# A change to a kernel

A Trainium2 kernel in raw Bass. Each change is traced through the code before it is run; then its result is given, and at the end why.

## The inputs

The reference program's inputs, by name, type and shape:

~~~text
x: float32 [8, 512, 256]
cond_256: float32 [8, 64]
L0_cond_q_right: float32 [4, 64]
L0_cond_spectral_gate: float32 [1, 1, 1, 64]
L0_ffn_W_in: float32 [256, 256]
L0_ffn_b_in: float32 [256]
L0_ffn_W_gate: float32 [256, 8]
L0_ffn_b_gate: float32 [8]
L0_ffn_W1: float32 [8, 256, 1024]
L0_ffn_b1: float32 [8, 1024]
L0_ffn_W2: float32 [8, 1024, 256]
L0_ffn_b2: float32 [8, 256]
L0_ffn_W_out: float32 [256, 256]
L0_ffn_b_out: float32 [256]
~~~

## The kernel

This version passes the check below. Parts that the changes do not touch are left out, as marked.

~~~python
import concourse.bass as bass
from concourse import mybir
from contextlib import ExitStack
def moe_program(nc, x, cond, q_right, gate, W_in, b_in, W_gate, b_gate, W1, b1, W2, b2, W_out, b_out, out):
    f32, f16, bf16, i32 = mybir.dt.float32, mybir.dt.float16, mybir.dt.bfloat16, mybir.dt.int32
    ALU, ACT, AX = mybir.AluOpType, mybir.ActivationFunctionType, mybir.AxisListType
    P = 128
    N, D = x.shape
    E, _, F = W1.shape
    KD, KF = D // P, F // P
    NT = N // P
    K = 2
    TS = 256
    H = TS // P
    NTILE = (K * N + E * (TS - 1)) // TS
    NA = NTILE * H
    CH = D // 4
    NCOND = cond.shape[0]
    XG = 4
    NG = NT // XG
    NP = NT // 2
    LG = 2
    LQ4 = 4
    LT = NT // LG
    zbuf = nc.dram_tensor("z_by_token", (N, 2 * D), f16, kind="Internal").ap()
    ybuf = nc.dram_tensor("y_by_choice", (K * N + NTILE * TS, D), f32, kind="Internal").ap()
    ctx = ExitStack()
    with ctx:
        def sb(name, shape, dt):
            return ctx.enter_context(nc.sbuf_tensor(name, shape, dt))
        def sem(name):
            return ctx.enter_context(nc.semaphore(name))
        bank = [ctx.enter_context(nc.psum_tensor(f"bank{i}", [P, 512], f32)) for i in range(8)]
        FB = [bank[i] for i in (0, 1, 6, 7)]
        XB = [bank[i] for i in (2, 3)]
        YB = [bank[i] for i in (4, 5)]
        LB = [bank[i] for i in (6, 7)]
        LASTB = [bank[i] for i in (4, 3)]
        NB4 = bank[4]
        TB = [bank[i] for i in (2, 3)]
        ZB = [bank[i] for i in (0, 1, 4, 5)]
        w1s = sb("w1s", [P, E, 2, KD, F], f16)
        w2s = sb("w2s", [P, E, 2, KF, D], f16)
        ident = sb("ident", [P, P], f32)
        ident16 = sb("ident16", [P, P], f16)
        ones = sb("ones", [P, P], f32)
        ones16 = sb("ones16", [P, P], f16)
        ones3 = sb("ones3", [3, P], bf16)
        before = sb("before", [P, P], f16)
        mask = sb("mask", [P, CH], f32)
        iota_row = sb("iota_row", [P, P], f32)
        iota_e = sb("iota_e", [P, E], f32)
        t16 = sb("t16", [P, NT], f16)
        iota16 = sb("iota16", [P, P, 2], f16)
        widx = sb("widx", [P, K, 2], f32)
        dhalf = sb("dhalf", [P, 2 * K, NA], f32)
        dsum = sb("dsum", [P, NA], f32)
        pad_row = sb("pad_row", [P, NA], f32)
        scan_keep = sb("scan_keep", [P, E, NT], f32)
        qsrc = sb("qsrc", [P, 4 + NCOND + 1], f32)
        wgr = sb("wgr", [P, KD, E], f32)
        brow = sb("brow", [E * KF + KD, P], f32)
        bgr = sb("bgr", [1, E], f32)
        b2b = sb("b2b", [P, E, D], f32)
        boutb = sb("boutb", [P, D], f32)
        wout = sb("wout", [P, KD, D], f32)
        sgn = sb("sgn", [P, 6, 4], f32)
        lq = sb("lq", [P, 2, 4], f32)
        rq = sb("rq", [P, 4, 4], f32)
        coef = sb("coef", [P, 2, 4], f32)
        ctmp = sb("ctmp", [P, 2, 4, 4], f32)
        nrm = sb("nrm", [P, 9, 2], f32)
        qsq = sb("qsq", [P, 16], f32)
        wg = sb("wg", [P, KD, P // LQ4], f32)
        bT = sb("bT", [P, E * KF + KD], f32)
        bg = sb("bg", [P, E], f32)
        front1 = w1s[:, 1:E].bitcast(f32).rearrange("p e l k f -> p (e l k f)")
        front2 = w2s[:, 1:E].bitcast(f32).rearrange("p e l k f -> p (e l k f)")
        def cut1(at, n, pattern, **sizes):
            return front1[:, at:at + n].rearrange(pattern, **sizes)
        def cut2(at, n, pattern, **sizes):
            return front2[:, at:at + n].rearrange(pattern, **sizes)
# ... lines 83 to 94 left out
        TE = NT * E
# ... lines 96 to 145 left out
        RAW = KD * F
# ... lines 147 to 152 left out
        RG = (3 * KF + 2 * KD) * TS
        gx = region[:, RG:RG + 2 * H * D].bitcast(f16).rearrange("p (s h d) -> p s h d", s=2, h=H)
        ysb = region[:, RG + 2 * H * D:RG + 4 * H * D].rearrange("p (s h d) -> p s h d", s=2, h=H)
        RR = RG + 4 * H * D
# ... lines 157 to 161 left out
        CT = 2
        NS = NT // CT
        SF = CT * K * D
        fin1 = w1s[:, 1:E].bitcast(f32).rearrange("p e l k f -> p (e l k f)")
        fin2 = w2s[:, 1:E].bitcast(f32).rearrange("p e l k f -> p (e l k f)")
        NF1 = (E - 1) * KD * F // SF
        def pairs(i):
            at = fin1[:, i * SF:(i + 1) * SF] if i < NF1 else fin2[:, (i - NF1) * SF:(i - NF1 + 1) * SF]
            return at.rearrange("p (t k d) -> p t k d", t=CT, k=K)
        ztok, y1r = (fin2[:, (NS - NF1 + i) * SF:(NS - NF1 + i + 1) * SF].rearrange(
            "p (s t d) -> p s t d", s=2, t=CT) for i in range(2))
        zt = fin2[:, (NS - NF1 + 2) * SF:(NS - NF1 + 3) * SF].rearrange("p (s t k c) -> p s t k c", s=2, t=CT, k=KD)
        XC = NT // 4
        xres = [region[:, RR:RR + XC * D], region[:, RR + XC * D:RR + 2 * XC * D],
                w1s[:, 0].bitcast(f32).rearrange("p l k f -> p (l k f)"),
                w2s[:, 0].bitcast(f32).rearrange("p l k f -> p (l k f)")]
        def residual(i):
            c, q = divmod(i, XC // CT)
            return xres[c][:, q * CT * D:(q + 1) * CT * D].rearrange("p (t d) -> p t d", t=CT)
        s_q, s_win, s_small, s_late = sem("q_loaded"), sem("win_loaded"), sem("small_loaded"), sem("late_loaded")
        s_gt = sem("gate_loaded")
# ... lines 183 to 201 left out
        s_wg = sem("gate_copied")
        s_xtp = sem("x_transposed")
        s_xt = sem("xt_copied")
        s_lgp, s_lgc, s_lgt = sem("logits_product"), sem("logits_copied"), sem("logits_transposed")
        s_zpr, s_zc, s_zsq = sem("z_product"), sem("z_copied"), sem("z_squared")
        s_zst = [sem(f"z_stored{i}") for i in range(4)]
        s_ml = sem("logits_less_max")
        s_exp = sem("exp_ready")
        s_m = sem("choices_ready")
        s_rank = sem("ranks_product")
        s_ord = sem("expert_order_ready")
        s_oh = sem("column_onehots_ready")
        s_ohu = sem("row_onehots_ready")
        s_ohp = sem("onehots_multiplied")
        s_te = sem("tile_ranks_ready")
        s_idx = sem("slot_map_ready")
        s_zn = sem("z_norm_ready")
        s_zt1, s_zt2 = sem("z_norm_transposed"), sem("z_norm_top_ready")
        s_zm = sem("z_norm_max_product")
        s_sq1, s_sq2 = sem("w1_squared"), sem("w2_squared")
        s_sp, s_s = sem("norms_summed"), sem("powers_ready")
        s_wh, s_wl = sem("weights_high"), sem("weights_low")
        s_bsq = sem("b1_squared")
        s_xmx, s_xm1 = sem("x_max_ready"), sem("x_max_transposed")
        s_xm2, s_xm3 = sem("x_top_ready"), sem("x_top_spread")
        s_wsq = sem("weff_squared")
        s_sx = sem("z_scale_ready")
        s_zlo = sem("z_split")
        s_ho = sem("exponents_ready")
        s_tab = sem("tables_ready")
        s_rte = sem("shares_ready")
        s_g = [sem(f"rows_gathered{i}") for i in range(2)]
        s_xd = [sem(f"rows_turned{i}") for i in range(2)]
        s_f = [sem(f"first_rows_gathered{i}") for i in range(H)]
        s_r0p = sem("first_rows_transposed")
        s_r0h, s_r0l = sem("first_rows_high"), sem("first_rows_low")
        s_mp = sem("mid_product")
        s_mf = sem("mid_relu")
        s_mh, s_mq = sem("mid_high"), sem("mid_split")
        s_yp, s_ys = sem("y_product"), sem("y_ready")
        s_sc = [sem(f"rows_scattered{i}") for i in range(2)]
        s_yi = [sem(f"pairs_loaded{i}") for i in range(NS)]
        s_y1 = sem("first_choice_scaled")
        s_z = sem("choices_mixed")
        s_zp = sem("mix_transposed")
        s_zt = sem("mix_copied")
        s_op = sem("out_product")
        s_xb = sem("x_plus_bias")
        s_o = sem("out_ready")
        s_xf = [sem(f"residual_loaded{i}") for i in range(4)]
        s_st = sem("out_stored")
        block = ctx.enter_context(nc.Block())
        x_t = x.rearrange("(t p) d -> p t d", p=P)
        out_t = out.rearrange("(t p) d -> p t d", p=P)
        z_t = zbuf.rearrange("(t p) d -> p t d", p=P)
        y_t = ybuf[0:K * N, :].rearrange("(t p k) d -> p t k d", p=P, k=K)
        def quarter(j, i):
            if i < 2:
                return raw1[:, i, :], w1s[:, j, 0, i, :], w1s[:, j, 1, i, :], s12[:, j, 0:1].bitcast(f32)
            k = slice((i - 2) * KF // 2, (i - 1) * KF // 2)
            return tuple(a.rearrange("p k d -> p (k d)") for a in (raw2[:, k], w2s[:, j, 0, k], w2s[:, j, 1, k])
                         ) + (s12[:, j, 1:2].bitcast(f32),)
        def later(i, n):
            return not isinstance(i, int) or i >= n
        GT = NT * P * K // TS // E
        def tiles(eng, step):
            for a in range(GT):
                step(a, a % 2, 0, a)
            with eng.Fori(1, E - 1) as g:
                for t in range(GT):
                    step(g * GT + t, t % 2, g, t)
            for a in range((E - 1) * GT, NTILE):
                step(a, a % 2, a // GT, a % GT)
        def combine(step):
            for i in range(NS):
                step(i, i % 2)
        XB0 = 30
        def load_channels(eng, half):
            rows = slice(half * CH, (half + 1) * CH)
            with nc.allow_non_contiguous_dma(reason="a few hundred words, one per channel"):
                eng.dma_start(qsrc[rows, 4:4 + NCOND], cond.rearrange("c q -> q c")).then_inc(s_q, 16)
                eng.dma_start(qsrc[rows, 0:4], q_right.rearrange("c q -> q c")).then_inc(s_q, 16)
        def load_gate(eng, half):
            rows = slice(half * CH, (half + 1) * CH)
            with nc.allow_non_contiguous_dma(reason="one word per channel"):
                eng.dma_start(qsrc[rows, 4 + NCOND:5 + NCOND], gate.rearrange("c q -> q c")).then_inc(s_gt, 16)
        @block.sync
        def _(sp):
            load_channels(sp, 0)
            sp.dma_start(winr[:], W_in.rearrange("(k p) n -> p k n", p=P)).then_inc(s_win, 16)
            for g in range(NG):
                sp.dma_start(xin[:, g * XG:(g + 1) * XG], x_t[:, g * XG:(g + 1) * XG, :]).then_inc(s_x[g], 16)
            sp.dma_start(wout[:], W_out.rearrange("(k p) n -> p k n", p=P)).then_inc(s_late, 16)
            sp.dma_start(boutb[:], b_out.partition_broadcast(P)).then_inc(s_late, 16)
            def load_w1(j):
                e = sp.value_load(order_i[0:1, j:j + 1], min_val=0, max_val=E - 1)
                if j:
                    sp.wait_ge(s_wl, 4 * j - 2)
                sp.dma_start(raw1[:], W1[bass.ds(e, 1)].rearrange("e (k p) f -> p (e k) f", p=P)).then_inc(s_w1, 16)
            def load_w2(j):
                e = sp.value_load(order_i[0:1, j:j + 1], min_val=0, max_val=E - 1)
                if j:
                    sp.wait_ge(s_wl, 4 * j)
                sp.dma_start(raw2[:], W2[bass.ds(e, 1)].rearrange("e (k p) f -> p (e k) f", p=P)).then_inc(s_w2, 16)
                sp.dma_start(b2b[:, j, :], b2[bass.ds(e, 1), :].rearrange("e d -> (e d)").partition_broadcast(P)
                             ).then_inc(s_w2, 16)
            def turn(a):
                sp.wait_ge(s_g[a % 2], 16 * H * ((a + 1) // 2))
                if a >= 2:
                    sp.wait_ge(s_mp, 4 * (a - 1))
                for h in range(H):
                    sp.dma_start(xsr[:, a % 2, :, h * P:(h + 1) * P], gx[:, a % 2, h, :], transpose=True
                                 ).then_inc(s_xd[a % 2], 16)
            def load_residual():
                sp.wait_ge(s_wl, 4 * E)
                sp.wait_ge(s_yp, N // TS + 1)
                for c in range(4):
                    sp.dma_start(xres[c].rearrange("p (t d) -> p t d", t=XC), x_t[:, c * XC:(c + 1) * XC, :]
                                 ).then_inc(s_xf[c], 16)
            def store_z(i):
                sp.wait_ge(s_zlo, i + 1)
                sp.dma_start(z_t[:, 2 * i:2 * i + 2, :], zst[:, i % 4].rearrange("p t l d -> p t (l d)")
                             ).then_inc(s_zst[i % 4], 16)
            for i in range(2):
                store_z(i)
            sp.wait_ge(s_ord, 1)
            load_w1(0)
            load_w2(0)
            for i in range(2, NP):
                store_z(i)
            sp.wait_ge(s_f[H - 1], 16)
            load_w1(1)
            turn(1)
            load_w2(1)
            for a in range(NTILE):
                if a + 2 < NTILE:
                    turn(a + 2)
                j = a // GT + 2
                if a % GT == 1 and j < E:
                    load_w1(j)
                if a % GT == 2 and j < E:
                    load_w2(j)
                if a == XB0 - 3:
                    load_residual()
            sp.wait_ge(s_sc[0], 16 * H * ((NTILE + 1) // 2))
            sp.wait_ge(s_sc[1], 16 * H * (NTILE // 2))
            for i in range(NS):
                sp.dma_start(pairs(i), y_t[:, i * CT:(i + 1) * CT]).then_inc(s_yi[i], 16)
            sp.wait_ge(s_st, 16 * NS)
        @block.gpsimd
        def _(pool):
            chain = [0]
            def link(ins):
                chain[0] += 1
                ins.then_inc(s_pc, 1)
                pool.wait_ge(s_pc, chain[0])
            g = nc.gpsimd
            link(g.memset(ident[:], 0.0))
            g.affine_select(out=ident[:], in_=ident[:], compare_op=ALU.not_equal, fill=1.0, base=0,
                            pattern=[[-1, P]], channel_multiplier=1).then_inc(s_id, 1)
            pool.wait_ge(s_id, 1)
            link(g.memset(mask[:], 0.0))
            link(g.affine_select(out=mask[:], in_=mask[:], compare_op=ALU.not_equal, fill=1.0, base=0,
                                 pattern=[[-1, CH]], channel_multiplier=1))
            g.affine_select(out=mask[:], in_=mask[:], compare_op=ALU.not_equal, fill=1.0, base=-CH,
                            pattern=[[-1, CH]], channel_multiplier=1).then_inc(s_mask, 1)
            link(g.memset(before[:], -1.0))
            link(g.affine_select(out=before[:], in_=before[:], compare_op=ALU.is_ge, fill=0.0, base=0,
                                 pattern=[[-1, P]], channel_multiplier=1))
            g.tensor_copy(ident16[:], ident[:])
            g.memset(ones[:], 1.0)
            g.memset(ones16[:], 1.0)
            g.memset(ones3[:], 1.0)
            g.memset(wg[:], 0.0)
            g.iota(iota_row[:], [[1, P]], base=0, channel_multiplier=0, allow_small_or_imprecise_dtypes=True)
            g.iota(iota_e[:], [[1, E]], base=-E, channel_multiplier=0, allow_small_or_imprecise_dtypes=True)
            g.iota(t16[:], [[0, 2], [P, NT // 2]], base=1, channel_multiplier=1, allow_small_or_imprecise_dtypes=True)
            g.iota(iota16[:], [[1, P], [0, 2]], base=0, channel_multiplier=0, allow_small_or_imprecise_dtypes=True)
            g.iota(widx[:], [[1, K], [K * N // 2, 2]], base=0, channel_multiplier=0,
                   allow_small_or_imprecise_dtypes=True)
            g.iota(pad_row[:], [[P, NA]], base=K * N + 2, channel_multiplier=1,
                   allow_small_or_imprecise_dtypes=True)
            link(g.memset(scan_keep[:], 1.0))
            g.memset(scan_keep[:, :, 0:1], 0.0).then_inc(s_const, 1)
            pool.wait_ge(s_b3f, 16)
            for q in range(3):
                link(g.tensor_copy(b3r[:, q, :], b3f[:, q, :]))
                if q < 2:
                    link(g.tensor_tensor(b3f[:, q + 1, :], b3f[:, q, :], b3r[:, q, :], ALU.subtract))
            link(g.tensor_scalar(bpc[:, 0, :], b3r[:, 0, :], ident[0:3, 0:1], None, ALU.mult))
            for q in range(1, 3):
# ... lines 393 to 403 left out
                link(g.tensor_scalar(low, u, hbr[:, 1, j:j + 1], 0.0, ALU.subtract, ALU.max))
                link(g.tensor_scalar(k2, low, hbr[:, 2, j:j + 1], -1.0, ALU.subtract, ALU.mult))
                link(g.tensor_scalar(k3, h12[:, j, 0:1], k2, hzf[:, 1:2], ALU.add, ALU.add))
                link(g.tensor_scalar(k4, h12[:, j, 1:2], k2, 127.0 - 77.0, ALU.subtract, ALU.add))
                link(g.tensor_scalar(k5, k2, 127.0, None, ALU.add))
                link(g.tensor_scalar(cbits[:, :, 0, j:j + 1], kk[:, 3:6, j:j + 1], 1.0, 254.0, ALU.max, ALU.min))
                link(g.tensor_scalar(cbits[:, :, 1, j:j + 1], cbits[:, :, 0, j:j + 1], float(1 << 23), None,
                                     ALU.mult))
                g.tensor_tensor(b1p[:, j, :], bT[:, 0:E * KF].rearrange("p (e c) -> p e c", e=E)[
                    :, bass.ds(e, 1), :].rearrange("p e c -> p (e c)"),
                    cbits[:, 2, 1, j:j + 1].bitcast(f32).to_broadcast([P, KF]), ALU.mult).then_inc(s_tab, 1)
            def gather(a):
                for h in range(H):
                    at = src[:, 1, a * H + h:a * H + h + 1]
                    g.indirect_dma_start(out=gx[:, a % 2, h, :], out_offset=None, in_=zbuf,
                                         in_offset=bass.IndirectOffsetOnAxis(ap=at, axis=0)
                                         ).then_inc(s_g[a % 2] if a else s_f[h], 16)
            def scatter(a):
                for h in range(H):
                    pool.wait_ge(s_ys, a + 1 + h * (a == NTILE - 1))
                    at = dst[:, a * H + h:a * H + h + 1]
                    g.indirect_dma_start(out=ybuf, out_offset=bass.IndirectOffsetOnAxis(ap=at, axis=0),
                                         in_=ysb[:, a % 2, h, :], in_offset=None).then_inc(s_sc[a % 2], 16)
            pool.wait_ge(s_idx, 1)
            for q in range(4):
                pool.wait_ge(s_zst[q], 16 * (NT // 8))
            gather(0)
            pool.wait_ge(s_ho, 1)
            table(0)
            gather(1)
            for a in range(NTILE):
                if a + 2 < NTILE:
                    if a == 0:
                        pool.wait_ge(s_r0p, 1)
                    else:
                        pool.wait_ge(s_xd[a % 2], 16 * H * ((a + 1) // 2))
                    gather(a + 2)
                if a % GT == 2 and a // GT + 1 < E:
                    table(a // GT + 1)
                if a:
                    scatter(a - 1)
            scatter(NTILE - 1)
            for i in range(NS):
                pool.wait_ge(s_o, i + 1)
                pool.dma_start(out_t[:, i * CT:(i + 1) * CT, :], residual(i)).then_inc(s_st, 16)
        @block.scalar
        def _(act):
            s = nc.scalar
            load_channels(act, 1)
            act.dma_start(brow[0:E * KF, :], b1.rearrange("e (c p) -> (e c) p", p=P)).then_inc(s_brow, 16)
            act.dma_start(brow[E * KF:E * KF + KD, :], b_in.rearrange("(k p) -> k p", p=P)).then_inc(s_brow, 16)
            for half in range(2):
                load_gate(act, half)
            act.dma_start(wgr[:], W_gate.rearrange("(k p) n -> p k n", p=P)).then_inc(s_small, 16)
            act.dma_start(bgr[:], b_gate.rearrange("(a e) -> a e", a=1)).then_inc(s_small, 16)
            act.dma_start(b3f[:, 0, :], b_in.partition_broadcast(3)).then_inc(s_b3f, 16)
            act.wait_ge(s_n2, 1)
            s.activation(nrm[:, 1, :], nrm[:, 0, :], ACT.Sqrt).then_inc(s_root, 1)
            s.activation(nrm[:, 8, :], nrm[:, 0, :], ACT.Exp, scale=0.0)
            def copy_xt(i):
                act.wait_ge(s_xtp, i + 1)
                s.activation(xt_sb[:, i].rearrange("p t k c -> p (t k c)"), TB[i % 2][:], ACT.Copy
                             ).then_inc(s_xt, 1)
            def exp(g):
                act.wait_ge(s_ml, g + 1)
                t = slice(g * LT, (g + 1) * LT)
                s.activation(ex[:, t], dl[:, t], ACT.Exp).then_inc(s_exp, 1)
            def z_out(i):
                act.wait_ge(s_zpr, i + 1)
                if i >= 4:
                    act.wait_ge(s_zst[i % 4], 16 * (i // 4))
                s.activation(zst[:, i % 4, :, 0, :], ZB[i % 4][:].rearrange("p (t d) -> p t d", t=2), ACT.Copy,
                             scale=sx[:, 0:1].bitcast(f32)).then_inc(s_zc, 1)
            def z_squares(i):
                act.wait_ge(s_zc, i + 1)
                if i:
                    act.wait_ge(s_zsq, i)
                s.activation(zj[:].rearrange("p (t d) -> p t d", t=2), zst[:, i % 4, :, 0, :], ACT.Square,
                             accum_out=zss[:, i:i + 1]).then_inc(s_zsq, 1)
            def w1_squares(j):
                act.wait_ge(s_w1, 16 * (j + 1))
                s.activation(w1s[:, j, 0].rearrange("p k f -> p (k f)"), raw1.rearrange("p k f -> p (k f)"),
                             ACT.Square, accum_out=wss[:, 0:1]).then_inc(s_sq1, 1)
            def w2_squares(j):
                act.wait_ge(s_w2, 32 * (j + 1))
                s.activation(w2s[:, j, 0].rearrange("p k f -> p (k f)"), raw2.rearrange("p k f -> p (k f)"),
                             ACT.Square, accum_out=wss[:, 1:2]).then_inc(s_sq2, 1)
            def piece(j, i):
                act.wait_ge(s_s, j + 1)
                raw, high, _, scale = quarter(j, i)
                s.activation(high, raw, ACT.Copy, scale=scale).then_inc(s_wh, 1)
            def copy_logits(g):
                act.wait_ge(s_lgp, g + 1)
                s.activation(lgt[:, g], LB[g][:], ACT.Copy).then_inc(s_lgc, 1)
# ... lines 498 to 517 left out
                if i == 6:
                    w1_squares(0)
                if i == 8:
                    w2_squares(0)
                if 12 < i < 15:
                    piece(0, i - 13)
            for i in range(2, 4):
                piece(0, i)
            act.wait_ge(s_te, 1)
            act.wait_ge(s_ho, 1)
            act.wait_ge(s_r0p, 1)
            s.activation(xsr[:, 0, 0:KD].rearrange("p m t -> p (m t)"), XB[0][:].bitcast(f16)[:, 0:KD * TS], ACT.Copy
                         ).then_inc(s_r0h, 1)
            def tile(a, par, j):
                r = act.value_load(tile_e[0:1, a:a + 1], min_val=0, max_val=E - 1)
                if a % GT == 0 and j < E:
                    act.wait_ge(s_tab, j + 1)
                for b in range(4):
                    act.wait_ge(s_mp, a * 4 + (b + 1))
                    if a:
                        act.wait_ge(s_mq, a * 4 + (b - 3))
                    for c in range(2):
                        f = 2 * b + c
                        m = s.activation(midf[:, b, c * TS:(c + 1) * TS], FB[b][:, c * TS:(c + 1) * TS], ACT.Relu,
                                         bias=b1p[:, bass.ds(r, 1), f:f + 1].rearrange("p e c -> p (e c)"),
                                         scale=cbits[:, 0, 1, bass.ds(r, 1)].bitcast(f32))
                    m.then_inc(s_mf, 1)
                if j + 1 < E:
                    if a % GT == 0:
                        w1_squares(j + 1)
                        w2_squares(j + 1)
                    if 0 < a % GT < 3:
                        for i in range(2):
                            piece(j + 1, 2 * (a % GT - 1) + i)
            for a in range(NTILE):
                tile(a, a % 2, a // GT)
            def copy_mix(i, par):
                act.wait_ge(s_zp, i + 1)
                if i >= 2:
                    act.wait_ge(s_op, i - 1)
                s.activation(zt[:, par].rearrange("p t k c -> p (t k c)"), bank[par][:], ACT.Copy).then_inc(s_zt, 1)
            def scale_first(i, par):
                act.wait_ge(s_yi[i], 16)
                act.wait_ge(s_rte, 1)
                if i >= 2:
                    act.wait_ge(s_z, (i - 1) * CT)
                for t in range(CT):
                    s.activation(y1r[:, par, t, :], pairs(i)[:, t, 0, :], ACT.Copy,
                                 scale=route[:, 0, i * CT + t:i * CT + t + 1]).then_inc(s_y1, 1)
                if i >= 1:
                    copy_mix(i - 1, 1 - par)
            combine(scale_first)
            copy_mix(NS - 1, (NS - 1) % 2)
        @block.vector
        def _(dve):
            v = nc.vector
            chain = [0]
            def link(ins):
                chain[0] += 1
                ins.then_inc(s_dc, 1)
                dve.wait_ge(s_dc, chain[0])
            def bc(ap, shape):
                return ap.to_broadcast(shape)
            link(v.memset(sgn[:], 1.0))
            flat = sgn[:].rearrange("p r m -> p (r m)")
            for at, n in ((1, 3), (7, 1), (9, 1), (14, 1)):
                v.memset(flat[:, at:at + n], -1.0)
            for rows, at, n in ((slice(0, CH), 17, 3), (slice(0, CH), 23, 1), (slice(CH, P), 18, 1),
                                (slice(CH, P), 21, 1)):
                last = v.memset(flat[rows, at:at + n], -1.0)
            link(last)
            dve.wait_ge(s_q, 16 * 4)
            def row(first, rows, r):
                t = qsrc[rows, first:first + 4].rearrange("p (c d) -> p c d", d=2)
                return t[:, ::(-1 if r & 2 else 1), ::(-1 if r & 1 else 1)]
            for half in range(2):
                rows = slice(half * CH, (half + 1) * CH)
                for k in range(2):
                    v.tensor_copy(lq[rows, k, :].rearrange("p (c d) -> p c d", d=2), row(4, rows, 2 * k + half))
            for j in range(4):
                last = v.tensor_copy(rq[:, j, :].rearrange("p (c d) -> p c d", d=2), row(0, slice(0, P), j))
            last.then_inc(s_lr, 1)
            dve.wait_ge(s_lr, 1)
            v.tensor_tensor(rq[:], rq[:], sgn[:, 0:4, :], ALU.mult)
            link(v.tensor_tensor(lq[:], lq[:], sgn[:, 4:6, :], ALU.mult))
            link(v.tensor_tensor(ctmp[:], bc(lq[:].unsqueeze(2), [P, 2, 4, 4]), bc(rq[:].unsqueeze(1), [P, 2, 4, 4]),
                                 ALU.mult))
            link(v.tensor_reduce(coef[:], ctmp[:], AX.X, ALU.add))
            dve.wait_ge(s_mask, 1)
            v.tensor_tensor(rt.rearrange("p k (i c) -> p (k i) c", i=4), bc(mask[:].unsqueeze(1), [P, 8, CH]),
# ... lines 608 to 613 left out
            def x_max(g):
                dve.wait_ge(s_x[g], 16)
                v.tensor_reduce(xmax[:, g:g + 1], xin[:, g * XG:(g + 1) * XG].rearrange("p t d -> p (t d)"), AX.X,
                                ALU.max, apply_absolute_value=True).then_inc(s_xmx, 1)
# ... lines 618 to 646 left out
            def powers(j, at):
                dve.wait_ge(s_sp, j + 1)
                link(v.tensor_copy(wn[:, j], at))
                link(v.tensor_scalar(hw[:, j], wn[:, j].bitcast(i32), 24, None, ALU.logical_shift_right))
                link(v.tensor_scalar(hk[:, j], hw[:, j], -1.0, 204.0, ALU.mult, ALU.add))
                v.tensor_scalar(s12[:, j], hk[:, j], 23, None, ALU.logical_shift_left).then_inc(s_s, 1)
                dve.wait_ge(s_s, j + 1)
            def piece(j, i):
                raw, high, low, scale = quarter(j, i)
                dve.wait_ge(s_wh, 4 * j + i + 1)
                v.scalar_tensor_tensor(low, raw, scale, high, ALU.mult, ALU.subtract).then_inc(s_wl, 1)
            def x_top():
                dve.wait_ge(s_xm1, 1)
                v.tensor_reduce(xtop[:], bank[5][0:1, 0:P], AX.X, ALU.max).then_inc(s_xm2, 1)
            def z_scale():
                dve.wait_ge(s_xm3, 1)
                v.tensor_copy(sqo[:, 1:1 + E], bank[5][:, 256:256 + E])
                link(v.tensor_scalar(zbd[:, 0:1], bank[5][:, 192:193], 2.0 * D, None, ALU.mult))
                link(v.tensor_tensor(zbd[:, 1:2], zbd[:, 0:1], bank[5][:, 257 + E:258 + E], ALU.mult))
                link(v.scalar_tensor_tensor(zbd[:, 2:3], bank[5][:, 256 + E:257 + E], 2.0, zbd[:, 1:2], ALU.mult,
                                            ALU.add))
                link(v.tensor_scalar(hz[:], zbd[:, 2:3].bitcast(i32), 24, None, ALU.logical_shift_right))
                link(v.tensor_scalar(sx[:, 1:2], hz[:], -1.0, 204.0, ALU.mult, ALU.add))
                v.tensor_scalar(sx[:, 0:1], sx[:, 1:2], 23, None, ALU.logical_shift_left).then_inc(s_sx, 1)
                dve.wait_ge(s_sx, 1)
            def exponents():
                v.tensor_scalar(ho[:, 1:1 + E], sqo[:, 1:1 + E].bitcast(i32), 24, None, ALU.logical_shift_right)
                link(v.tensor_copy(hzf[:, 0:1], hz[:]))
                v.tensor_copy(hf[:, 1:1 + E], ho[:, 1:1 + E])
                v.tensor_scalar(hzf[:, 1:2], hzf[:, 0:1], 127.0 - 154.0, None, ALU.add)
                link(v.tensor_scalar(hzf[:, 2:3], hzf[:, 0:1], -77.0, None, ALU.add))
            def z_low(i):
                dve.wait_ge(s_zc, i + 1)
                for t in range(2):
                    last = v.scalar_tensor_tensor(zst[:, i % 4, t, 1, :], ZB[i % 4][:, t * D:(t + 1) * D],
                                                  sx[:, 0:1].bitcast(f32), zst[:, i % 4, t, 0, :], ALU.mult,
                                                  ALU.subtract)
                last.then_inc(s_zlo, 1)
# ... lines 685 to 689 left out
                def wide(i):
                    return bc(mx[:, i, t].unsqueeze(2), T3)
# ... lines 692 to 755 left out
            NB = NT // 2
# ... lines 757 to 807 left out
            def shares():
                link(v.tensor_scalar(mx[:, 3, :], mx[:, 2, :], 1.0, None, ALU.add))
                link(v.reciprocal(route[:, 0, :], mx[:, 3, :]))
                v.tensor_tensor(route[:, 1, :], route[:, 0, :], mx[:, 2, :], ALU.mult).then_inc(s_rte, 1)
            def y_out(a, par):
                r = dve.value_load(tile_e[0:1, a:a + 1], min_val=0, max_val=E - 1)
                dve.wait_ge(s_yp, a + 1)
                if a >= 2:
                    dve.wait_ge(s_sc[par], a // 2 * (16 * H))
                for h in range(H):
                    last = v.scalar_tensor_tensor(ysb[:, par, h, :], YB[par][:, h * D:(h + 1) * D],
                                                  cbits[:, 1, 1, bass.ds(r, 1)].bitcast(f32),
                                                  b2b[:, bass.ds(r, 1), :].rearrange("p e d -> p (e d)"),
                                                  ALU.mult, ALU.add)
                last.then_inc(s_ys, 1)
# ... lines 823 to 838 left out
            def add_bias(i):
                c, q = divmod(i, NS // 4)
                if q == 0:
                    dve.wait_ge(s_xf[c], 16)
                v.tensor_tensor(residual(i), residual(i), bc(boutb[:].unsqueeze(1), [P, CT, D]), ALU.add
                                ).then_inc(s_xb, 1)
            dve.wait_ge(s_te, 1)
            dve.wait_ge(s_r0p, 1)
            v.tensor_copy(xsr[:, 0, KD:2 * KD].rearrange("p m t -> p (m t)"), XB[1][:].bitcast(f16)[:, 0:KD * TS]
                          ).then_inc(s_r0l, 1)
            dve.wait_ge(s_tab, 1)
            dve.wait_ge(s_late, 16 * 2)
            for a in range(NTILE):
                tile(a, a % 2, a // GT)
                for i in range(2 * (a - XB0), 2 * (a - XB0) + 2):
                    if 0 <= i < NS:
                        add_bias(i)
            r = dve.value_load(tile_e[0:1, NTILE - 1:NTILE], min_val=0, max_val=E - 1)
            dve.wait_ge(s_sc[0], NTILE // 2 * (16 * H))
            for h in range(H):
                dve.wait_ge(s_yp, NTILE + h)
                v.scalar_tensor_tensor(ysb[:, 0, h, :], LASTB[h][:, 0:D],
                                       cbits[:, 1, 1, bass.ds(r, 1)].bitcast(f32),
                                       b2b[:, bass.ds(r, 1), :].rearrange("p e d -> p (e d)"), ALU.mult, ALU.add
                                       ).then_inc(s_ys, 1)
            def finish(i, par):
                dve.wait_ge(s_op, i + 1)
                dve.wait_ge(s_xb, i + 1)
                v.tensor_tensor(residual(i), bank[2 + par][:].rearrange("p (t d) -> p t d", t=CT), residual(i),
                                ALU.add).then_inc(s_o, 1)
            def mix(i, par):
                if i >= 2:
                    dve.wait_ge(s_zp, i - 1)
                for t in range(CT):
                    dve.wait_ge(s_y1, i * CT + t + 1)
                    v.scalar_tensor_tensor(ztok[:, par, t, :], pairs(i)[:, t, 1, :],
                                                  route[:, 1, i * CT + t:i * CT + t + 1], y1r[:, par, t, :],
                                                  ALU.mult, ALU.add).then_inc(s_z, 1)
                if i >= 2:
                    finish(i - 2, par)
            combine(mix)
            finish(NS - 2, 0)
            finish(NS - 1, 1)
        @block.tensor
        def _(pe):
            mm, tr = nc.tensor.matmul, nc.tensor.transpose
            NR = E * KF + KD
            pe.wait_ge(s_id, 1)
            for i in range(12):
                mm(bank[5][:, 0:P], ident[:], ident[:], start=True, stop=True)
            pe.wait_ge(s_brow, 16 * 2)
            tr(bank[7][:, 0:NR], brow[:], ident[0:NR, 0:NR]).then_inc(s_btp, 1)
            def x_pair(i):
                g = 2 * i // XG
                pe.wait_ge(s_x[g], 16)
                if i >= 2:
                    pe.wait_ge(s_xt, i - 1)
                for t in range(2):
                    for k in range(KD):
                        last = tr(TB[i % 2][:, (t * KD + k) * P:(t * KD + k + 1) * P],
                                  xin[:, 2 * i + t, k * P:(k + 1) * P], ident[:])
                last.then_inc(s_xtp, 1)
            def logits_half(g):
                pe.wait_ge(s_xt, (g + 1) * NP // 2)
                for k in range(KD):
                    for q in range(LQ4):
                        t = g * LT + q * (LT // LQ4)
                        last = mm(LB[g][q * (P // LQ4):(q + 1) * (P // LQ4), :], wg[:, k, :],
                                  xt_t[:, t:t + LT // LQ4, k, :], start=(k == 0), stop=(k == KD - 1))
                last.then_inc(s_lgp, 1)
            def logits_t(g):
                pe.wait_ge(s_lgc, g + 1)
                for b in range(LT // LQ4):
                    last = tr(LB[g][:, b * P:(b + 1) * P], lgt[:, g, b * P:(b + 1) * P], ident[:])
                last.then_inc(s_lgt, 1)
            def z_pair(i):
                if i >= 4:
                    pe.wait_ge(s_zlo, i - 3)
                if i == 3:
                    pe.wait_ge(s_sx, 1)
                mm(ZB[i % 4][:], ones3[:], bin3[:], start=True, stop=False, skip_group_check=True)
                for t in range(2):
                    for k in range(KD):
                        last = mm(ZB[i % 4][:, t * D:(t + 1) * D], xt_sb[:, i, t, k, :], weff[:, k, :],
                                  start=False, stop=(k == KD - 1), skip_group_check=True)
                last.then_inc(s_zpr, 1)
            def rows_of_slots(k):
                pe.wait_ge(s_ohu, k + 1)
                pe.wait_ge(s_oh, k + 1)
                for t in range(NT):
                    half, i = divmod(t, NT // 2)
                    m = 2 * k + half
                    last = mm(bank[7][:, m * NA:(m + 1) * NA], ohb[:, k, t // 2, :, t % 2],
                              oha[:, k, t // 2, :, t % 2], start=(i == 0), stop=(i == NT // 2 - 1))
                last.then_inc(s_ohp, 1)
# ... lines 934 to 937 left out
            for ki in range(KD):
                for kj in range(KD):
                    mm(bank[1][:, ki * D:(ki + 1) * D], rt[:, kj, ki * P:(ki + 1) * P], winr[:, kj, :],
                       start=(kj == 0), stop=(kj == KD - 1))
            for kd in range(KD):
                for kj in range(KD):
                    last = mm(bank[6][:, kd * D:(kd + 1) * D], winr[:, kj, kd * P:(kd + 1) * P], rt[:, kj, :],
                              start=(kj == 0), stop=(kj == KD - 1))
            last.then_inc(s_wep, 1)
# ... lines 947 to 951 left out
            for ki in range(KD):
                for kd in range(KD):
                    mm(bank[7][:, 128 + ki * E:128 + (ki + 1) * E], wefft[:, kd, ki * P:(ki + 1) * P], wgr[:, kd, :],
                       start=(kd == 0), stop=(kd == KD - 1))
            pe.wait_ge(s_rep, 1)
            for kd in range(KD):
                mm(bank[7][:, 192:192 + E], binrep[:, kd, :], wgr[:, kd, :], start=(kd == 0), stop=False)
            mm(bank[7][:, 192:192 + E], ones[0:1, :], bgr[:], start=False, stop=True).then_inc(s_wgp, 1)
            for i in range(5, 8):
                x_pair(i)
            def norms(j, at):
                pe.wait_ge(s_sq1, j + 1)
                pe.wait_ge(s_sq2, j + 1)
                mm(at, ones[:], wss[:], start=True, stop=True).then_inc(s_sp, 1)
            pe.wait_ge(s_wg, 1)
            pe.wait_ge(s_b3, 1)
# ... lines 968 to 980 left out
            pe.wait_ge(s_wsq, 1)
            mm(bank[5][:, 256:256 + E + 2], ones[:], bss[:], start=True, stop=True)
            mm(bank[5][:, 192:193], ones[0:1, :], xtop[:], start=True, stop=True).then_inc(s_xm3, 1)
            for i in range(2, NP):
                z_pair(i)
                if i == 2:
                    pe.wait_ge(s_m, LG)
                    m_et = m16[:].rearrange("p e t -> p (e t)")
                    mm(TB[0][:, 0:E * NT], before[:], m_et, start=True, stop=True)
                    mm(TB[0][:, E * NT:2 * E * NT], ones16[:], m_et, start=True, stop=True).then_inc(s_rank, 1)
                if i == 11:
                    rows_of_slots(0)
# ... lines 993 to 998 left out
            pe.wait_ge(s_zt2, 1)
            mm(NB4[:, 0:1], ones[0:1, :], ztop[:], start=True, stop=True).then_inc(s_zm, 1)
            def w1_at(e, l, k, c):
                return w1s[:, bass.ds(e, 1), l, k, c * P:(c + 1) * P].rearrange("p e f -> p (e f)")
            def w2_at(e, l, c):
                return w2s[:, bass.ds(e, 1), l, c, :].rearrange("p e f -> p (e f)")
            def first_layer(a, par, e, count, rank=None):
# ... lines 1006 to 1010 left out
                for b in range(4):
                    if later(a, 1):
                        pe.wait_ge(s_mf, a * 4 + (b - 3))
                    for c in range(2):
                        o = FB[b][:, c * TS:(c + 1) * TS]
                        for k in range(KD):
                            w = w1_at(e, 0, k, 2 * b + c)
                            mm(o, w, xs[:, par, 0, k, :], start=(k == 0), stop=False)
                            mm(o, w, xs[:, par, 1, k, :], start=False, stop=False)
                            last = mm(o, w1_at(e, 1, k, 2 * b + c), xs[:, par, 0, k, :], start=False,
                                      stop=(k == KD - 1))
                    last.then_inc(s_mp, 1)
                    if b == 1 and rank is not None:
                        norms(rank, XB[0][:, 0:2])
            def last_rows(e):
                pe.wait_ge(s_ys, NTILE - 2)
                pe.wait_ge(s_mq, NTILE * 4)
                for h in range(H):
                    for f in range(KF):
                        b, c = divmod(f, 2)
                        for l, w in ((0, 0), (1, 0), (0, 1)):
                            last = mm(LASTB[h][:, 0:D],
                                      mids[:, 0, l, b, c * TS + h * P:c * TS + (h + 1) * P], w2_at(e, w, f),
                                      start=(f == 0 and l == 0 and w == 0), stop=(f == KF - 1 and w == 1))
                    last.then_inc(s_yp, 1)
            def second_layer(a, par, e):
                if later(a, 2):
                    pe.wait_ge(s_ys, a - 1)
                for b in range(4):
                    pe.wait_ge(s_mq, a * 4 + (b + 1))
                    for c in range(2):
                        f = 2 * b + c
                        for l, w in ((0, 0), (1, 0), (0, 1)):
                            for h in range(H):
                                last = mm(YB[par][:, h * D:(h + 1) * D],
                                          mids[:, par, l, b, c * TS + h * P:c * TS + (h + 1) * P], w2_at(e, w, f),
                                          start=(f == 0 and l == 0 and w == 0 and h == 0),
                                          stop=(f == KF - 1 and w == 1), skip_group_check=True)
                last.then_inc(s_yp, 1)
            def expert(a):
                return pe.value_load(tile_e[0:1, bass.ds(a, 1)], min_val=0, max_val=E - 1)
            def tile(a, par, g, t):
                e = expert(a)
                if t == 0 and (not isinstance(a, int) or g < E):
                    pe.wait_ge(s_wl, g * 4 + 4)
                split = not isinstance(a, int) or g + 1 < E
                first_layer(a, par, e, g * (GT // 2) + (t + 1) // 2, g + 1 if t == 1 and split else None)
                if later(a, 1):
                    last = expert(a - 1)
                    if t == 2 and split:
                        pe.wait_ge(s_s, g + 2)
                    second_layer(a - 1, 1 - par, last)
            for h in range(H):
                pe.wait_ge(s_f[h], 16)
                for m in range(2 * KD):
                    at = m % KD * TS + h * P
                    last = tr(XB[m // KD][:].bitcast(f16)[:, at:at + P], gx[:, 0, h, m * P:(m + 1) * P], ident16[:])
            last.then_inc(s_r0p, 1)
            pe.wait_ge(s_te, 1)
            tiles(pe, tile)
            last_rows(expert(NTILE - 1))
            def project(i, par):
                pe.wait_ge(s_zt, i + 1)
                if i >= 2:
                    pe.wait_ge(s_o, i - 1)
                for t in range(CT):
                    for k in range(KD):
                        last = mm(bank[2 + par][:, t * D:(t + 1) * D], zt[:, par, t, k, :], wout[:, k, :],
                                  start=(k == 0), stop=(k == KD - 1))
                last.then_inc(s_op, 1)
            def mix_t(i, par):
                if i >= 2:
                    pe.wait_ge(s_zt, i - 1)
                for t in range(CT):
                    pe.wait_ge(s_z, i * CT + t + 1)
                    for k in range(KD):
                        last = tr(bank[par][:, (t * KD + k) * P:(t * KD + k + 1) * P],
                                  ztok[:, par, t, k * P:(k + 1) * P], ident[:])
                last.then_inc(s_zp, 1)
                if i >= 1:
                    project(i - 1, 1 - par)
            combine(mix_t)
            project(NS - 1, (NS - 1) % 2)
_ARGS = ['x', 'cond_256', 'L0_cond_q_right', 'L0_cond_spectral_gate', 'L0_ffn_W_in', 'L0_ffn_b_in', 'L0_ffn_W_gate',
         'L0_ffn_b_gate', 'L0_ffn_W1', 'L0_ffn_b1', 'L0_ffn_W2', 'L0_ffn_b2', 'L0_ffn_W_out', 'L0_ffn_b_out']
def kernel(**inputs):
    import numpy as _np
    import concourse.bacc as _bacc
    from concourse import mybir as _mybir
    from concourse.bass_utils import run_bass_kernel_spmd as _run
    nc = _bacc.Bacc("TRN2", target_bir_lowering=False, num_devices=1)
    arrays, args = {}, []
    for name in _ARGS:
        a = _np.ascontiguousarray(inputs[name])
        if name == 'x':
            a = a.reshape(-1, a.shape[-1])
        if name == 'L0_cond_spectral_gate':
            a = a.reshape(1, -1)
        arrays[f"in_{name}"] = a
        args.append(nc.dram_tensor(f"in_{name}", a.shape, _mybir.dt.from_np(a.dtype), kind="ExternalInput").ap())
    shape = _np.shape(inputs['x'])
    out = nc.dram_tensor("out_0", (shape[0] * shape[1], shape[2]), _mybir.dt.float32, kind="ExternalOutput").ap()
    moe_program(nc, *args, out)
    r = _run(nc, [arrays], core_ids=[0])
    return r.results[0]["out_0"].reshape(shape)
~~~

## The check

Each version is built for the chip and then run in the instruction-level simulator with its race detector on. The run must end, and the outputs must be finite and agree with the reference within bounds. A version can fail by a data race, a semaphore race, a deadlock, NaN or inf, wrong values, a read of memory that it has not written, or a refusal by the build. The simulator fills memory that was never written with NaN and refuses most reads of bytes that still belong to an earlier tile.

## Change 1, to the kernel above

~~~diff
--- before.py
+++ after.py
@@ -36,6 +36,7 @@
         YB = [bank[i] for i in (4, 5)]
         LB = [bank[i] for i in (6, 7)]
         LASTB = [bank[i] for i in (4, 3)]
+        ENDB = [bank[i] for i in (3, 4)]
         NB4 = bank[4]
         TB = [bank[i] for i in (2, 3)]
         ZB = [bank[i] for i in (0, 1, 4, 5)]
@@ -241,6 +242,7 @@
         s_yp, s_ys = sem("y_product"), sem("y_ready")
         s_sc = [sem(f"rows_scattered{i}") for i in range(2)]
         s_yi = [sem(f"pairs_loaded{i}") for i in range(NS)]
+        s_y0 = [sem(f"first_pairs_loaded{t}") for t in range(CT)]
         s_y1 = sem("first_choice_scaled")
         s_z = sem("choices_mixed")
         s_zp = sem("mix_transposed")
@@ -345,9 +347,17 @@
                     load_residual()
             sp.wait_ge(s_sc[0], 16 * H * ((NTILE + 1) // 2))
             sp.wait_ge(s_sc[1], 16 * H * (NTILE // 2))
-            for i in range(NS):
+            for t in range(CT):
+                sp.dma_start(pairs(0)[:, t:t + 1], y_t[:, t:t + 1]).then_inc(s_y0[t], 16)
+            for i in range(1, NS):
                 sp.dma_start(pairs(i), y_t[:, i * CT:(i + 1) * CT]).then_inc(s_yi[i], 16)
-            sp.wait_ge(s_st, 16 * NS)
+            sp.wait_ge(s_o, NS - 1)
+            sp.dma_start(out_t[:, (NS - 2) * CT:(NS - 1) * CT, :], residual(NS - 2)).then_inc(s_st, 16)
+            for t in range(CT):
+                sp.wait_ge(s_o, NS + t)
+                sp.dma_start(out_t[:, (NS - 1) * CT + t:(NS - 1) * CT + t + 1, :], residual(NS - 1)[:, t:t + 1]
+                             ).then_inc(s_st, 16)
+            sp.wait_ge(s_st, 16 * (NS + 1))
         @block.gpsimd
         def _(pool):
             chain = [0]
@@ -443,7 +453,7 @@
                 if a:
                     scatter(a - 1)
             scatter(NTILE - 1)
-            for i in range(NS):
+            for i in range(NS - 2):
                 pool.wait_ge(s_o, i + 1)
                 pool.dma_start(out_t[:, i * CT:(i + 1) * CT, :], residual(i)).then_inc(s_st, 16)
         @block.scalar
@@ -557,11 +567,14 @@
                     act.wait_ge(s_op, i - 1)
                 s.activation(zt[:, par].rearrange("p t k c -> p (t k c)"), bank[par][:], ACT.Copy).then_inc(s_zt, 1)
             def scale_first(i, par):
-                act.wait_ge(s_yi[i], 16)
+                if i:
+                    act.wait_ge(s_yi[i], 16)
                 act.wait_ge(s_rte, 1)
                 if i >= 2:
                     act.wait_ge(s_z, (i - 1) * CT)
                 for t in range(CT):
+                    if i == 0:
+                        act.wait_ge(s_y0[t], 16)
                     s.activation(y1r[:, par, t, :], pairs(i)[:, t, 0, :], ACT.Copy,
                                  scale=route[:, 0, i * CT + t:i * CT + t + 1]).then_inc(s_y1, 1)
                 if i >= 1:
@@ -878,7 +891,11 @@
                     finish(i - 2, par)
             combine(mix)
             finish(NS - 2, 0)
-            finish(NS - 1, 1)
+            dve.wait_ge(s_xb, NS)
+            for t in range(CT):
+                dve.wait_ge(s_op, NS + t)
+                v.tensor_tensor(residual(NS - 1)[:, t], ENDB[t][:, 0:D], residual(NS - 1)[:, t], ALU.add
+                                ).then_inc(s_o, 1)
         @block.tensor
         def _(pe):
             mm, tr = nc.tensor.matmul, nc.tensor.transpose
@@ -1090,7 +1107,13 @@
                 if i >= 1:
                     project(i - 1, 1 - par)
             combine(mix_t)
-            project(NS - 1, (NS - 1) % 2)
+            pe.wait_ge(s_zt, NS)
+            pe.wait_ge(s_o, NS - 2)
+            for t in range(CT):
+                for k in range(KD):
+                    last = mm(ENDB[t][:, 0:D], zt[:, (NS - 1) % 2, t, k, :], wout[:, k, :], start=(k == 0),
+                              stop=(k == KD - 1))
+                last.then_inc(s_op, 1)
 _ARGS = ['x', 'cond_256', 'L0_cond_q_right', 'L0_cond_spectral_gate', 'L0_ffn_W_in', 'L0_ffn_b_in', 'L0_ffn_W_gate',
          'L0_ffn_b_gate', 'L0_ffn_W1', 'L0_ffn_b1', 'L0_ffn_W2', 'L0_ffn_b2', 'L0_ffn_W_out', 'L0_ffn_b_out']
 def kernel(**inputs):
~~~

### Trace

1. The hunks in order.
 (a) `ENDB` names banks 3 and 4.
 (b) `s_y0` adds CT = 2 semaphores.
 (c) In sync, the load of `pairs(0)` becomes two loads on `s_y0[t]`, and the others start at i = 1. Sync gains three output stores on `s_st`, guarded by `s_o`. The closing wait becomes `16 * (NS + 1)`.
 (d) The gpsimd store loop becomes `range(NS - 2)`.
 (e) `scale_first` waits on `s_y0[t]` when i = 0, and on `s_yi[i]` otherwise.
 (f) On vector, `finish(NS - 1, 1)` becomes two adds from `ENDB[t]`, each incrementing `s_o`.
 (g) On tensor, `project(NS - 1, ...)` becomes two two-matmul groups into `ENDB[t]`, each incrementing `s_op`.

2. Sizes. The left-out lines do not state N, D and E. `CH = D // 4`, with rows `half * CH` for two halves and a second diagonal at `-CH`, gives CH = 64, D = 256, KD = 2. `XB0 = 30` with two biases per tile, together with `i == 11` inside `range(2, NP)`, fits NT = 32, NP = 16, NS = 16. E = 8 then gives NTILE = 39 and GT = 4. The counts below use NS = 16. The relations hold in terms of NS, with NS even, as the unchanged `finish(NS - 2, 0)` already assumes.

3. First loads. `pairs(0)[:, t:t + 1]` is [P, 1, 2, 256] and `y_t[:, t:t + 1]` is [P, 1, 2, 256], so the shapes match. Both loads stand after the two `s_sc` waits, so every scatter into `ybuf` has landed. Destinations for t = 0 and t = 1 are disjoint. Each load has its own semaphore, so a value of 16 means that load and no other, which is the one-per-in-flight-slot practice of the Trainium skill's page on DMA.

4. Who reads `pairs(0)`? ACT reads `pairs(i)[:, t, 0, :]` after `act.wait_ge(s_y0[t], 16)`. DVE reads `pairs(0)[:, t, 1, :]` after `dve.wait_ge(s_y1, i * CT + t + 1)`, that is 1 for t = 0 and 2 for t = 1.
 Could `s_y1` reach 1 before pair 0 has landed? Its first increment belongs to the t = 0 activation, issued after the wait on `s_y0[0]`. The second belongs to t = 1, after `s_y0[1]`. ACT is strict FIFO in the skill's page on TensorE, so the counts cannot be swapped. Both reads are covered.

5. Is any wait left on `s_yi[0]`, which nothing increments now? `scale_first` is the printed reader, and it has `if i:` in front. For i = 1 it waits `s_yi[1]`, and for i = 15 `s_yi[15]`; both are loaded by `range(1, NS)`. The unused semaphore stalls nothing.

6. Does the earlier start of i = 0 overwrite live weights? `y1r` and `pairs(0)` lie over expert weights. The loads still follow the full `s_sc` totals, which include the last scatter. That scatter follows `s_ys`, which follows `s_yp` from `last_rows`, so PE's last weight reads precede. ACT's write of `y1r` follows `s_y0[0]`. Closed.

7. Final projection on PE. Waits: `pe.wait_ge(s_zt, NS)` = 16 and `pe.wait_ge(s_o, NS - 2)` = 14. The removed `project(15, 1)` waited `s_zt` at 16 and `s_o` at i - 1 = 14, so no wait was dropped. `copy_mix(15, 1)` writes `zt[:, 1]` and makes `s_zt` 16; PE reads `zt[:, (NS - 1) % 2]` = `zt[:, 1]`. Right buffer.

8. Bank 3. Its previous write is `project(13, 1)` and its reader is `finish(13, 1)`, which makes `s_o` 14. The wait covers that. Only columns 0:256 are now used, and DVE reads `ENDB[0][:, 0:D]`.
 Bank 4. Who touched it last? `LASTB[0]` is bank 4, and DVE reads it in the last tile's `scalar_tensor_tensor`, which increments `s_ys`. That feeds the scatter, then `s_sc`, then the pair loads, then `s_y1`, `s_z`, `s_zp` and `s_zt`; PE waits on `s_zt`. `mix_t` uses `bank[par]`, banks 0 and 1, and `project` uses banks 2 and 3. So bank 4 is idle during the combine, and the new access is ordered behind its last reader.

9. Collisions at the end. PE writes bank 4 for t = 1 while DVE may be reading bank 3 for t = 0, or bank 2 in `finish(14, 0)`. These are different banks, which the Trainium skill's PSUM page allows. With the old placement, both halves in bank 3, this overlap would have been a collision; the separate bank removes it. DVE on bank 3 waits `s_op` 16, after the t = 0 group, and PE does not write bank 3 again.
 Accumulation: k = 0 has `start`, k = 1 has `stop`, and each group has its own bank, so neither clears the other's bits.

10. `s_op` by hand. `project(0..14)` gives 15, the t = 0 group 16, the t = 1 group 17. `finish(14, 0)` waits 15; the new adds wait `NS + t` = 16 and 17. The last `copy_mix` asks 14. All waits are reachable, and each count belongs to one increment, as matmuls complete in program order.

11. `s_o` by hand. `finish(0..13)` runs inside `mix(2..15)` and gives 14; `finish(14, 0)` gives 15; the new adds give 16 and 17. Sync waits 15 for `residual(14)`, 16 for half 0 of `residual(15)`, 17 for half 1. Gpsimd waits 1 to 14 for residuals 0 to 13. Each store follows its own writer.
 Cycle check: PE's wait for 14 needs `finish(13)`, which needs `s_op` 14, from `project(13)` inside `mix_t(14)`, already issued. `mix(15)` issues its `s_z` increments before `finish(13)`, so `mix_t(15)` is not held. No cycle.

12. New DVE operands. `residual(NS - 1)[:, t]` is [P, 256], and `ENDB[t][:, 0:D]` is [P, 256] fp32. There is one PSUM input and one SBUF input, with the output in SBUF in place at identical addresses. `dve.wait_ge(s_xb, NS)` = 16 is what `finish(15)` asked, so the bias add precedes.

13. Output coverage and `s_st`. Gpsimd writes slices 0 to 27, sync 28:30, 30:31 and 31:32. All 32 are written once. DMAs: 14 + 1 + 2 = 17 = NS + 1, so the wait of 272 is the exact total.
 Increments now come from a gpsimd queue and the sync queue on one semaphore. Can a partial mix meet the wait? Each DMA contributes 16 in all, and only all 17 reach 272; there is no intermediate wait on `s_st`. The Trainium skill does not say that the two kinds of queue may not share a semaphore.
 Sync reaches its stores only after issuing all the pair loads, which need nothing from `s_o`.

14. Names and space. `CT` and `NS` are defined before `s_y0`, and `ENDB` sits beside the bank list. No SBUF is added. Two semaphores more fit on the printed count, though left-out lines declare some.

15. Weighing. No fault was met in any hunk. The riskiest new access is the matmul into bank 4, closed by `pe.wait_ge(s_zt, NS)`, whose chain goes back to the last DVE read of that bank; for bank 3 it is `pe.wait_ge(s_o, NS - 2)`. A small doubt stays on the mixed queues behind `s_st`, where the single total wait is sound. The forecast is that the version passes.

Verdict before the run: it passes the check (chance of passing: 90 in 100).

### Result

The version failed with a semaphore race.

~~~text
SemaphoreRace: SP (I-554) increments semaphore 223:out_stored from 224 to 240 and is not ordered after Pool (I-15687)'s wait for it >= 224, which can be met by Pool (I-1488) (incremented it to 16), Pool (I-1490) (incremented it to 32), Pool (I-1492) (incremented it to 48), Pool (I-1494) (incremented it to 64), Pool (I-1496) (incremented it to 80), Pool (I-1498) (incremented it to 96), Pool (I-1500) (incremented it to 112), Pool (I-1502) (incremented it to 128), Pool (I-1504) (incremented it to 144), Pool (I-1506) (incremented it to 160), Pool (I-1508) (incremented it to 176), Pool (I-1510) (incremented it to 192), Pool (I-1512) (incremented it to 208), Pool (I-1514) (incremented it to 224) and also by Pool (I-1490) (incremented it to 32), Pool (I-1492) (incremented it to 48), Pool (I-1494) (incremented it to 64), Pool (I-1496) (incremented it to 80), Pool (I-1498) (incremented it to 96),
~~~

## Trying a fix

Pool (I-15687) waits for `out_stored` >= 224, and SP (I-554) raises it from 224 to 240 without being ordered after that wait. The message is cut during its second list. Change 1 gives Pool 14 stores, 14 * 16 = 224, and puts three SP stores on the same `s_st`. No printed Pool line waits on it; the wait likely closes Pool's stream over its own DMAs. SP's `s_o` waits order its stores after DVE's adds, not after Pool's stores completed, so an SP increment can stand in for a missing Pool one. Step 13 counted only the 272 wait. The repair must keep SP increments off Pool's count. A separate semaphore does so; an SP wait for 224 first would hold the final stores behind Pool's. Other printed Pool DMA semaphores have Pool increments only.

~~~diff
--- before.py
+++ after.py
@@ -253,4 +253,5 @@
         s_xf = [sem(f"residual_loaded{i}") for i in range(4)]
         s_st = sem("out_stored")
+        s_se = sem("last_out_stored")
         block = ctx.enter_context(nc.Block())
         x_t = x.rearrange("(t p) d -> p t d", p=P)
@@ -353,10 +354,11 @@
                 sp.dma_start(pairs(i), y_t[:, i * CT:(i + 1) * CT]).then_inc(s_yi[i], 16)
             sp.wait_ge(s_o, NS - 1)
-            sp.dma_start(out_t[:, (NS - 2) * CT:(NS - 1) * CT, :], residual(NS - 2)).then_inc(s_st, 16)
+            sp.dma_start(out_t[:, (NS - 2) * CT:(NS - 1) * CT, :], residual(NS - 2)).then_inc(s_se, 16)
             for t in range(CT):
                 sp.wait_ge(s_o, NS + t)
                 sp.dma_start(out_t[:, (NS - 1) * CT + t:(NS - 1) * CT + t + 1, :], residual(NS - 1)[:, t:t + 1]
-                             ).then_inc(s_st, 16)
-            sp.wait_ge(s_st, 16 * (NS + 1))
+                             ).then_inc(s_se, 16)
+            sp.wait_ge(s_st, 16 * (NS - 2))
+            sp.wait_ge(s_se, 16 * (CT + 1))
         @block.gpsimd
         def _(pool):
~~~

`s_st` is then raised only by Pool's 14 stores and ends at 224, so Pool's wait counts no other queue's increment. `s_se` is raised only by SP's three stores, and the closing waits ask for the exact totals 224 and 48. The new risks are one more semaphore, with number 223 already in use and a limit of 256, and a fault at the end that the first message hid. Banks 3 and 4 are ordered by printed waits, so a pass is likely. Chance of passing: 89 in 100.

The patched version passed the check.

The run confirms that the race is gone once `s_se` takes the three SP stores and `s_st` keeps only Pool's; the patched version was not run on a chip. The patch cures the fault and gives up no overlap: the final stores still start on `s_o` alone, and SP still waits for every store. Where Pool's wait comes from stays unshown, and the split stores and banks were not tested alone.

## Why change 1 failed

A wait for at least a count tolerates an increment it did not count, but which can stand in for a counted one, only if that increment is ordered after the wait or after the increments counted. The sync stores here were ordered after neither. The rule is the checker's; the DMA page's one semaphore per in-flight slot points the same way. Before the change all 16 stores were Pool's.

Chip harm is unclear: sync's 272 still needs all 17 stores, but what follows Pool's wait is not printed.

The trace in hindsight. Step 13 went wrong. It asked "Can a partial mix meet the wait?" and closed with "there is no intermediate wait on `s_st`". It examined only sync's total and took the printed waits for all the waits.

The same step also argued from a supposed silence of the skill, which is no evidence that a shared semaphore is safe. It missed the DMA page's warning that, with two DMAs in flight on one semaphore, a count can pass before the earlier one lands. Step 3 had praised one semaphore per in-flight slot for `s_y0`. Two queues adding to `s_st`, one with `range(NS - 2)` and one with three stores, were plain in the diff.

Step 15 kept the mixed queues as a small doubt and again closed it by the total. The count of 17 stores and the value 272 were right. In the patched version each of the two queues has its own count.

To carry over. When part of a queue's DMA stores move to another engine, give the moved stores their own semaphore. A total that needs every increment does not protect a wait for a smaller count, and such a wait need not appear in the kernel's printed text.
